# Two normalized layers with routed experts, attention and a state scan

A Trainium2 kernel in raw Bass, and a series of changes to it. Each change is traced through the code, then its result is given.

The kernel is written with explicit semaphores on five engines: sync issues the loads, the tensor engine does transposes and matmuls into eight PSUM banks, and the scalar, vector and gpsimd engines do the elementwise work. The inputs of many matmuls are split into high and low parts, and `product` sums three partial products. The first layer runs one `turn` per batch, each of `STEPS` hidden tiles for `EPI` experts with attention steps woven in; the last `turn` is peeled out of the `Fori` loop. The second layer takes fresh norm statistics and runs shared experts and then expert groups through rings of state buffers. A `Chain` gives each instruction an increment and waits for it, and cross-engine counts order one engine against another.

## The inputs

The reference program's inputs, by name, type and shape:

~~~text
L0_attn_x: float32 [4, 512, 128]
L0_attn_wq: float32 [128, 128]
L0_attn_wk: float32 [128, 128]
L0_attn_wv: float32 [128, 128]
L0_attn_wa: float32 [128, 256]
L0_attn_wg: float32 [128, 128]
L0_attn_wo: float32 [128, 128]
L0_attn_rms_scale: float32 [128]
L0_ffn_wqkv: float32 [24, 128]
L0_ffn_w1: float32 [8, 704, 128]
L0_ffn_w2: float32 [8, 128, 352]
L1_attn_A_log: float32 [128, 16]
L1_attn_B_mat: float32 [128, 16]
L1_attn_C_mat: float32 [128, 16]
L1_attn_D_vec: float32 [128]
L1_attn_W_dt: float32 [128, 128]
L1_attn_b_dt: float32 [128]
L1_ffn_router_w: float32 [128, 64]
L1_ffn_router_b: float32 [64]
L1_ffn_w1: float32 [64, 128, 32]
L1_ffn_b1: float32 [64, 32]
L1_ffn_w2: float32 [64, 32, 128]
L1_ffn_b2: float32 [64, 128]
L1_ffn_sw1: float32 [2, 128, 256]
L1_ffn_sb1: float32 [2, 256]
L1_ffn_sw2: float32 [2, 256, 128]
L1_ffn_sb2: float32 [2, 128]
~~~

## The kernel

This version passes the check below. Parts that the changes do not touch are left out, as marked.

~~~python
import math
from contextlib import ExitStack
import concourse.bass as bass
from concourse import mybir
ALU = mybir.AluOpType
ACT = mybir.ActivationFunctionType
AX = mybir.AxisListType.X
F32 = mybir.dt.float32
F32R = mybir.dt.float32r
BF16 = mybir.dt.bfloat16
P = 128
TB = 512
ROUND_TURN = 1.5 * 2.0 ** 10
ROUND_INT = 1.5 * 2.0 ** 23
V_RMS, V_D, V_BDT, V_SB2, V_SB1, V_B1 = 0, 1, 2, 3, 5, 9
N_VEC = 25
class Chain:
    def __init__(self, eng, sem, at=0):
        self.eng, self.sem, self.base, self.n = eng, sem, at, 0
    def __call__(self, ins):
        ins.then_inc(self.sem, 1)
        self.n += 1
        self.wait()
    def wait(self):
        self.eng.wait_ge(self.sem, self.base + self.n)
def program(nc, x, wq, wk, wv, wa, wg, wo, rms_scale, wqkv, w1, w2, A_log, B_mat, C_mat, D_vec, W_dt, b_dt,
            router_w, router_b, rw1, rb1, rw2, rb2, sw1, sb1, sw2, sb2, out):
    NB, T, D = x.shape
    NTOK = NB * T
    NT = NTOK // P
    TPB = TB // P
    E0, F2, _ = w1.shape
    F = F2 // 2
    FT = [(s, min(P, F - s)) for s in range(0, F, P)]
    NF = len(FT)
    E1, _, H1 = rw1.shape
    GE = P // H1
    NG = E1 // GE
    NS = A_log.shape[1]
    ES, _, HS = sw1.shape
    NSH = ES * HS // P
    LN_EPS, RMS_EPS = 1e-5, 1e-6
    TOPK = 2
    assert D == P and T == TB and NS == NG and E0 == 2 * NB and NF == 3
    x_v = x.rearrange("b (c p) d -> p (b c) d", p=P)
    out_v = out.rearrange("b (c p) d -> p (b c) d", p=P)
    def row(a):
        return a.rearrange("(a d) -> a d", a=1)
    with ExitStack() as ctx:
        def sb(name, shape, dt=F32):
            return ctx.enter_context(nc.sbuf_tensor(name, shape, dt))
        def sem(name):
            return ctx.enter_context(nc.semaphore(name))
        ident = sb("ident", [P, P])
        sel = sb("sel", [P, NG * P], BF16)
        ones = sb("ones", [P, TB])
        half_pi = sb("half_pi", [P, 1])
        proj_raw = sb("proj_raw", [P, 6, P])
        proj_hi = sb("proj_hi", [P, 6, P], F32R)
        proj_lo = sb("proj_lo", [P, 6, P], F32R)
        wo_sb = sb("wo_sb", [P, P])
        turn_raw = sb("turn_raw", [P, 2, P])
        turn_hi = sb("turn_hi", [P, 2, P], F32R)
        turn_lo = sb("turn_lo", [P, 2, P], F32R)
        rout_raw = sb("rout_raw", [P, E1])
        rout_hi = sb("rout_hi", [P, E1], F32R)
        rout_lo = sb("rout_lo", [P, E1], F32R)
        rbias = sb("rbias", [E1, 1])
        sw1_raw = sb("sw1_raw", [P, ES, HS])
        sw1_hi = sb("sw1_hi", [P, ES, HS], F32R)
        sw1_lo = sb("sw1_lo", [P, ES, HS], F32R)
        sw2_sb = sb("sw2_sb", [P, NSH, P])
        b2_sb = sb("b2_sb", [E1, P])
        vec_raw = sb("vec_raw", [N_VEC, P])
        vec_t = sb("vec_t", [P, N_VEC])
        b1_half = sb("b1_half", [P, NG])
        sb2_sum = sb("sb2_sum", [P, 1])
        ssm_raw = sb("ssm_raw", [P, 3, NS])
        ssm_a = sb("ssm_a", [P, NS])
        ssm_cb = sb("ssm_cb", [P, NS])
        res = sb("res", [P, NT, P])
# ... lines 82 to 86 left out
        xr_lo = sb("xr_lo", [P, NTOK], F32R)
        stats = sb("stats", [P, NT, 6])
        mv = sb("mv", [P, NT, 2])
        nrm = sb("nrm", [P, 6, NT])
        qkv = sb("qkv", [P, NT, 3 * E0])
        pair = sb("pair", [P, NT, E0 * E0])
        pair2 = sb("pair2", [P, NT, E0 * E0])
        rsm = sb("rsm", [P, 4, NT, E0])
        rrow = sb("rrow", [P, 3, NT])
        score0 = sb("score0", [P, NT, E0])
        e_raw1 = [sb(f"e_raw1_{j}", [P, 2 * NF, P]) for j in range(2)]
        e_raw2 = [sb(f"e_raw2_{j}", [P, F]) for j in range(2)]
# ... lines 99 to 120 left out
        psum = ctx.enter_context(nc.psum_tensor("psum", [P, 8, TB], F32))
        ps = [psum[:, n, :] for n in range(8)]
        x_in = [sem(f"x_in{b}") for b in range(NB)]
        turn_in, proj_in, late_in = sem("turn_in"), sem("proj_in"), sem("late_in")
        e_in = [sem(f"e_in{j}") for j in range(2)]
        g_in = [sem(f"g_in{j}") for j in range(2)]
        g_w2_in = [sem(f"g_w2_in{j}") for j in range(2)]
        dve_own, act_own, pool_own = sem("dve_own"), sem("act_own"), sem("pool_own")
        out_done = sem("out_done")
        consts_ready = sem("consts_ready")
        var_ready, root_ready, rms_ready = sem("var_ready"), sem("root_ready"), sem("rms_ready")
        tok_ready = sem("tok_ready")
        small_turned, small_copied = sem("small_turned"), sem("small_copied")
        weights_split = sem("weights_split")
        turned, hi_ready, lo_ready = sem("turned"), sem("hi_ready"), sem("lo_ready")
        qkv_t_made, qkv_t_copied = sem("qkv_t_made"), sem("qkv_t_copied")
        qkv_made, qkv_copied = sem("qkv_made"), sem("qkv_copied")
        r0_arg, r0_exp = sem("r0_arg"), sem("r0_exp")
        e_turned, e_copied, e_split, w2_ready = sem("e_turned"), sem("e_copied"), sem("e_split"), sem("w2_ready")
        a_made, g_made, silu_done, gated = sem("a_made"), sem("g_made"), sem("silu_done"), sem("gated")
        o_made, o_added = sem("o_made"), sem("o_added")
        att_pe, att_act, att_dve, att_pool = sem("att_pe"), sem("att_act"), sem("att_dve"), sem("att_pool")
        dt_made, dt_left, sp_exp, sp_log = sem("dt_made"), sem("dt_left"), sem("sp_exp"), sem("sp_log")
        sp_poly, win_ready = sem("sp_poly"), sem("win_ready")
        lg_made, lg_biased = sem("lg_made"), sem("lg_biased")
# ... lines 146 to 153 left out
        def product(pe, acc, w_hi, w_lo, m_hi, m_lo):
            pe.matmul(acc, w_hi, m_hi, start=True, stop=False)
            pe.matmul(acc, w_lo, m_hi, start=False, stop=False)
            return pe.matmul(acc, w_hi, m_lo, start=False, stop=True)
        def blk(buf, b):
            return buf[:, b * TB:(b + 1) * TB]
        act_passed, pool_passed = sem("act_passed"), sem("pool_passed")
        NBLK = NB
        EPI = 2
        STEPS = EPI * NBLK * NF
        OUTS = EPI * NBLK
        N_ATT_PE, N_ATT_ACT, N_ATT_DVE, N_ATT_POOL = 7, 16, 25, 4
        CW_STEPS = (3, 4, 7, 8)
        GPI = 2
        GSTEPS = GPI * NBLK
        hid_ring = [hid[:, r, 0, :] for r in range(2)]
        c1_ring = [hid[:, r, 1, :] for r in range(2)]
        RING = 4
# ... lines 172 to 176 left out
        A = {n: a[:, :] for n, a in at.items()}
        qkv_t = hid[:, :, :, :].rearrange("p a b t -> p (a b t)")[0:3 * E0, :]
        block = ctx.enter_context(nc.Block())
        @block.sync
        def _(sp):
            def load_expert(e, j):
                for half in range(2):
                    r0 = half * F
                    sp.dma_start(e_raw1[j][:, half * NF:half * NF + 2, :],
                                 w1[e, r0:r0 + 2 * P, :].rearrange("... (c p) d -> ... p c d", p=P)
                                 ).then_inc(e_in[j], 16)
                    sp.dma_start(e_raw1[j][0:FT[2][1], half * NF + 2, :],
                                 w1[e, r0 + 2 * P:r0 + F, :]).then_inc(e_in[j], 16)
                sp.dma_start(e_raw2[j][:, :], w2[e, :, :]).then_inc(e_in[j], 16)
            def load_group(g, j):
                load_group_w1(g, j)
                load_group_w2(g, j)
            def load_group_w1(g, j):
                sp.dma_start(g_raw1[j][:, :, :], rw1[bass.ds(g * GE, GE), :, :].rearrange("e d h -> d e h")
                             ).then_inc(g_in[j], 16)
            def load_group_w2(g, j):
                sp.dma_start(g_w2[j][:, :], rw2[bass.ds(g * GE, GE), :, :].rearrange("e h d -> (e h) d")
                             ).then_inc(g_w2_in[j], 16)
            for b in range(NB):
                sp.dma_start(res[:, b * TPB:(b + 1) * TPB, :], x_v[:, b * TPB:(b + 1) * TPB, :]).then_inc(x_in[b], 16)
            sp.dma_start(turn_raw[0:3 * E0, 0, :], wqkv).then_inc(turn_in, 16)
            sp.dma_start(turn_raw[:, 1, :], W_dt).then_inc(turn_in, 16)
            sp.dma_start(vec_raw[V_RMS:V_RMS + 1, :], row(rms_scale)).then_inc(turn_in, 16)
            sp.dma_start(vec_raw[V_D:V_D + 1, :], row(D_vec)).then_inc(turn_in, 16)
            sp.dma_start(vec_raw[V_BDT:V_BDT + 1, :], row(b_dt)).then_inc(turn_in, 16)
            sp.dma_start(vec_raw[V_SB2:V_SB2 + ES, :], sb2).then_inc(turn_in, 16)
            sp.dma_start(vec_raw[V_SB1:V_SB1 + NSH, :], sb1.rearrange("e (c h) -> (e c) h", h=P)
                         ).then_inc(turn_in, 16)
# ... lines 210 to 217 left out
            load_expert(1, 1)
            sp.dma_start(rout_raw[:, :], router_w).then_inc(late_in, 16)
            sp.dma_start(rbias[:, :], router_b.rearrange("(e a) -> e a", a=1)).then_inc(late_in, 16)
            sp.dma_start(sw1_raw[:, :, :], sw1.rearrange("e d h -> d e h")).then_inc(late_in, 16)
            sp.dma_start(sw2_sb[:, :, :], sw2.rearrange("e (c h) d -> h (e c) d", h=P)).then_inc(late_in, 16)
            sp.dma_start(b2_sb[:, :], rb2).then_inc(late_in, 16)
            for n, w in enumerate((A_log, B_mat, C_mat)):
                sp.dma_start(ssm_raw[:, n, :], w).then_inc(late_in, 16)
            load_group(0, 0)
            load_group(1, 1)
# ... lines 228 to 244 left out
        def _(pool):
# ... lines 246 to 255 left out
            def split(src, hi, lo):
                own(pool.tensor_scalar(hi, src, 1.0, 0.0, ALU.mult, ALU.add))
                own(pool.tensor_tensor(lo, src, hi.bitcast(F32), ALU.subtract))
# ... lines 259 to 261 left out
            def expert_w1(j):
                split(e_t[j][:, :], e_hi[j][:, :], e_lo[j][:, :])
                pool.nop().then_inc(e_split, 1)
            def expert_w2(j):
                own(pool.tensor_scalar(e_w2[j][:, :, :], e_w2_t[j][:, :, :], 1.0, 0.0, ALU.mult, ALU.add))
                pool.nop().then_inc(w2_ready, 1)
# ... lines 268 to 276 left out
            own(pool.memset(cw_l[:, :], 0.0))
            pool.wait_ge(late_in, 16 * 8)
            split(rout_raw[:, :], rout_hi[:, :], rout_lo[:, :])
            split(sw1_raw[:, :, :], sw1_hi[:, :, :], sw1_lo[:, :, :])
            own(pool.tensor_tensor(ssm_cb[:, :], ssm_raw[:, 1, :], ssm_raw[:, 2, :], ALU.mult))
            pool.nop().then_inc(weights_split, 1)
            def split_group(j):
                split(g_raw1[j][:, :, :].rearrange("p e h -> p (e h)"), g_hi[j][:, :], g_lo[j][:, :])
                pool.nop().then_inc(g_split, 1)
# ... lines 286 to 289 left out
            def turn(i, last):
                nonlocal own
                own = Chain(pool, pool_own, i * 3 * EPI + n0)
                def attend(out, a, b, op):
                    pool.nop().then_inc(pool_passed, 1)
                    pool.tensor_tensor(out, a, b, op).then_inc(att_pool, 1)
                def dve_step(n):
                    pool.wait_ge(att_dve, i * N_ATT_DVE + 1 + n)
                def next_expert(j):
                    pool.wait_ge(e_copied, i * 2 * EPI + 2 * EPI + 2 * j + 1)
                    pool.wait_ge(g_made, i * STEPS + (j + 1) * NBLK * NF)
                    pool.nop().then_inc(pool_passed, 1)
                    expert_w1(j)
                    pool.wait_ge(e_copied, i * 2 * EPI + 2 * EPI + 2 * j + 2)
                    pool.wait_ge(o_made, i * OUTS + (j + 1) * NBLK + 2)
                    pool.nop().then_inc(pool_passed, 1)
                    expert_w2(j)
                pool.wait_ge(att_act, i * N_ATT_ACT + 1 + 9)
                attend(A["q"], A["q"], A["sq"], ALU.mult)
                dve_step(12)
                attend(A["ai"], A["theta"], A["ar"], ALU.subtract)
                if not last:
                    next_expert(0)
                dve_step(18)
                attend(A["mag"], A["kv"], A["neg"], ALU.mult)
                dve_step(20)
                attend(A["ai"], A["ai"], A["neg"], ALU.mult)
                if not last:
                    next_expert(1)
            with pool.Fori(0, NB - 1) as i:
                turn(i, False)
            turn(NB - 1, True)
            own = Chain(pool, pool_own, n0 + (NB - 1) * 3 * EPI)
            for b in range(NBLK):
                pool.wait_ge(sp_exp, b + 1)
# ... lines 325 to 332 left out
            pool.wait_ge(cw_turned, NBLK)
            own(pool.tensor_scalar(y_t, u_t, vec_t[:, V_D:V_D + 1], 0.0, ALU.mult, ALU.add))
            n0 = own.base + own.n
            def group_turn(i, last):
                own = Chain(pool, pool_own, i * (GSTEPS + 2 * GPI) + n0)
                for s in range(GSTEPS):
                    j, tb = divmod(s, NBLK)
# ... lines 340 to 347 left out
            def own_split(own, j):
                src = g_raw1[j][:, :, :].rearrange("p e h -> p (e h)")
                pool.nop().then_inc(pool_passed, 1)
                own(pool.tensor_scalar(g_hi[j][:, :], src, 1.0, 0.0, ALU.mult, ALU.add))
                own(pool.tensor_tensor(g_lo[j][:, :], src, g_hi[j][:, :].bitcast(F32), ALU.subtract))
                pool.nop().then_inc(g_split, 1)
            pool.nop().then_inc(y_added, 2)
            with pool.Fori(0, NG // GPI - 1) as i:
                group_turn(i, False)
            group_turn(NG // GPI - 1, True)
            pool.nop().then_inc(y_done, 1)
        @block.scalar
        def _(act):
            act.wait_ge(var_ready, 1)
            act.activation(nrm[:, 1, :], nrm[:, 0, :], ACT.Sqrt).then_inc(root_ready, 1)
            act.wait_ge(var_ready, 2)
            act.activation(nrm[:, 4, :], nrm[:, 3, :], ACT.Sqrt).then_inc(root_ready, 1)
            for b in range(NBLK):
                act.wait_ge(turned, b + 1)
                act.activation(blk(xn_hi, b), ps[b][:, :], ACT.Copy).then_inc(hi_ready, 1)
            def copy_w1(j, before):
                act.wait_ge(e_turned, before + 1)
                own(act.activation(e_t[j][:, :].rearrange("p (n f) -> p n f", f=F), psum[:, 6:8, 0:F], ACT.Copy))
                act.nop().then_inc(e_copied, 1)
            def copy_w2(j, before, bank):
                act.wait_ge(e_turned, before + 2)
                own(act.activation(e_w2_t[j][:, 0:2, :], ps[bank][:, 0:2 * P].rearrange("p (c d) -> p c d", d=P),
                                   ACT.Copy))
                own(act.activation(e_w2_t[j][0:FT[2][1], 2, :], ps[bank][0:FT[2][1], 2 * P:3 * P], ACT.Copy))
                act.nop().then_inc(e_copied, 1)
            own = Chain(act, act_own)
            act.wait_ge(consts_ready, 2)
            for b in range(NBLK):
                act.wait_ge(qkv_t_made, b + 1)
                act.activation(blk(qkv_t, b), ps[b][0:3 * E0, :], ACT.Copy).then_inc(qkv_t_copied, 1)
            copy_w1(0, 0)
            copy_w2(0, 0, 4)
            act.wait_ge(r0_arg, 1)
            act.activation(pair[:, :, :], pair[:, :, :], ACT.Exp).then_inc(r0_exp, 1)
            act.wait_ge(rms_ready, 1)
            act.wait_ge(tok_ready, NT)
            for t in range(NT):
                act.activation(xr_tok[:, t, :], xn_tok[:, t, :], ACT.Copy, scale=nrm[:, 5, t:t + 1]
                               ).then_inc(tok_ready, 1)
            copy_w1(1, 2)
            copy_w2(1, 2, 5)
            for b in range(NBLK):
                act.wait_ge(turned, NBLK + b + 1)
                act.activation(blk(xr_hi, b), ps[4 + b][:, :], ACT.Identity,
                               scale=vec_t[:, V_RMS:V_RMS + 1]).then_inc(hi_ready, 1)
            act.wait_ge(r0_arg, 2)
            act.activation(rsm[:, 1, :, :], rsm[:, 1, :, :], ACT.Exp).then_inc(r0_exp, 1)
            act.nop().then_inc(silu_done, 2)
            act.nop().then_inc(att_act, 1)
            n0 = own.n
            def turn(i, last):
                nonlocal own
                att = Chain(act, att_act, i * N_ATT_ACT + 1)
                own = Chain(act, act_own, i * 3 * EPI + n0)
                def pe_step(n):
                    act.wait_ge(att_pe, i * N_ATT_PE + n)
                def dve_step(n):
                    act.wait_ge(att_dve, i * N_ATT_DVE + 1 + n)
                def attention(s):
                    if s == 2:
                        pe_step(2)
                        att(act.activation(A["k"], ps[6][:, :], ACT.Copy))
                    if s == 5:
                        pe_step(3)
                        att(act.activation(A["ar"], ps[6][:, :], ACT.Copy))
                        att(act.activation(A["sq"], A["ar"], ACT.Square))
                    if s == 6:
                        pe_step(4)
                        att(act.activation(A["ai"], ps[7][:, :], ACT.Copy))
                        att(act.activation(A["m2"], A["ai"], ACT.Square))
                        att(act.activation(A["neg"], A["ar"], ACT.Abs))
                    if s == 8:
                        pe_step(5)
                        dve_step(3)
                        att(act.activation(A["sq"], ps[6][:, :], ACT.Silu))
                        att(act.activation(A["mag"], A["m2"], ACT.Sqrt))
                    if s == 9:
                        pe_step(6)
                        att(act.activation(A["q"], ps[7][:, :], ACT.Copy))
                    if s == 11:
                        att(act.activation(A["decay"], A["mag"], ACT.Sigmoid))
                        dve_step(7)
                        att(act.activation(A["theta"], A["k"], ACT.Arctan))
                    if s == 17:
                        dve_step(17)
                        att(act.activation(A["m2"], A["theta"], ACT.Abs))
                        att(act.activation(A["mag"], A["theta"], ACT.Sin, scale=math.pi))
                        att(act.activation(A["k"], A["m2"], ACT.Sin, scale=-math.pi, bias=half_pi[:, 0:1]))
                        att(act.activation(A["theta"], A["mag"], ACT.Square))
                        att(act.activation(A["m2"], A["theta"], ACT.Copy, scale=-2.0, bias=1.0))
                for s in range(STEPS):
                    M = FT[s % NF][1]
# ... lines 445 to 456 left out
                        copy_w2(0, copied, 6)
                    if s == 18:
                        act.wait_ge(e_split, i * EPI + 2)
                        copy_w1(1, copied + 2)
                    if s == 21:
                        act.wait_ge(w2_ready, i * EPI + 2)
                        copy_w2(1, copied + 2, 7)
                assert att.n == N_ATT_ACT
            with act.Fori(0, NB - 1) as i:
                turn(i, False)
            turn(NB - 1, True)
            own = Chain(act, act_own, n0 + (NB - 1) * 3 * EPI)
            act.wait_ge(late_in, 16 * 8)
            act.wait_ge(var_ready, 3)
            act.activation(nrm[:, 1, :], nrm[:, 0, :], ACT.Sqrt).then_inc(root_ready, 1)
            for b in range(NBLK):
                act.wait_ge(turned, 2 * NBLK + b + 1)
                own(act.activation(blk(u_t, b), ps[b][:, :], ACT.Copy))
                act.activation(blk(xn_hi, b), blk(u_t, b), ACT.Copy).then_inc(hi_ready, 1)
            own(act.activation(ssm_a[:, :], ssm_raw[:, 0, :], ACT.Exp))
            own(act.activation(ssm_a[:, :], ssm_a[:, :], ACT.Copy, scale=-1.0))
            own(act.activation(b1_half[:, :], vec_t[:, V_B1:V_B1 + NG], ACT.Copy, scale=0.5))
            for b in range(NBLK):
                act.wait_ge(dt_made, b + 1)
                own(act.activation(blk(dt_t, b), ps[4 + b][:, :], ACT.Identity, bias=vec_t[:, V_BDT:V_BDT + 1]))
                act.nop().then_inc(dt_left, 1)
            for b in range(NBLK):
                e = softplus_bufs[b][0]
                own(act.activation(e[:, :], blk(dt_t, b), ACT.Abs))
                own(act.activation(e[:, :], e[:, :], ACT.Exp, scale=-1.0))
                act.nop().then_inc(sp_exp, 1)
            act.wait_ge(r1_arg, 1)
            act.activation(pair[:, :, :], pair[:, :, :], ACT.Exp).then_inc(r1_exp, 1)
            for b in range(NBLK):
                e, l, _ = softplus_bufs[b]
                act.activation(l[:, :], e[:, :], ACT.Ln, bias=1.0).then_inc(sp_log, 1)
            def copy_cw(b):
                act.wait_ge(cw_turned, b + 1)
                if b >= 2:
                    act.wait_ge(b2_used, b - 1)
                act.activation(cw_b2[:, b % 2, :], ps[b % 2][0:E1, :], ACT.Copy, scale=2.0).then_inc(cw_copied, 1)
            for c in range(NSH * NBLK):
                k, tb = divmod(c, NBLK)
                for b, at_step in enumerate(CW_STEPS):
                    if c == at_step:
                        copy_cw(b)
                act.wait_ge(sh_made, c + 1)
                if c >= 2:
                    act.wait_ge(sh_used, c - 1)
                act.activation(hid[:, c % 2, 2, :], ps[2 + c % 2][:, :], ACT.Silu,
                               bias=vec_t[:, V_SB1 + k:V_SB1 + k + 1]).then_inc(sh_silu, 1)
            act.activation(nrm[:, 5, 0:1], nrm[:, 0, 0:1], ACT.Exp)
            act.nop().then_inc(tanh_done, 2)
            act.nop().then_inc(weighted, RING)
            def decay(i, s):
                act.wait_ge(scanned, i * GSTEPS + s + 1)
                act.nop().then_inc(act_passed, 1)
                act.activation(decay_ring[s % RING][:, :], blk(dt_t, s % NBLK), ACT.Exp,
                               scale=ssm_a[:, bass.ds(i * GPI + s // NBLK, 1)]).then_inc(decay_ready, 1)
            def group_turn(i, last):
                for s in range(GSTEPS):
                    g = i * GPI + s // NBLK
                    act.wait_ge(h_made, i * GSTEPS + s + 1)
                    act.wait_ge(c1_done, i * GSTEPS + s + 1)
                    act.nop().then_inc(act_passed, 1)
                    act.activation(sil[:, s % 2, :], ps[s % 2][:, :], ACT.Tanh, scale=0.5,
                                   bias=b1_half[:, bass.ds(g, 1)]).then_inc(tanh_done, 1)
                    if s + 2 < GSTEPS:
                        decay(i, s + 2)
# ... lines 526 to 529 left out
                    act.nop().then_inc(act_passed, 1)
                    act.activation(term_ring[s % 2][:, :], state_ring[s % RING][:, :], ACT.Copy,
                                   scale=ssm_cb[:, bass.ds(g, 1)]).then_inc(weighted, 1)
            act.wait_ge(win_ready, NBLK)
            for s in range(2):
                decay(0, s)
            with act.Fori(0, NG // GPI - 1) as i:
                group_turn(i, False)
            group_turn(NG // GPI - 1, True)
        @block.vector
        def _(dve):
            own = Chain(dve, dve_own)
            def norm_stats(layer, done=0):
                for t in range(done, NT):
                    if layer == 0 and t % TPB == 0:
                        dve.wait_ge(x_in[t // TPB], 16)
                    dve.bn_stats(stats[:, t, :], res[:, t, :]).then_inc(dve_own, 1)
                own.n += NT - done
                own.wait()
                for t in range(NT):
                    dve.bn_aggr(mv[:, t, :], stats[:, t, :]).then_inc(dve_own, 1)
                own.n += NT
                own.wait()
                own(dve.tensor_scalar(nrm[:, 0, :], mv[:, :, 1], LN_EPS, None, ALU.add))
                dve.nop().then_inc(var_ready, 1)
            norm_stats(0)
            dve.wait_ge(small_turned, 1)
            own(dve.tensor_copy(vec_t[:, :], ps[7][:, 0:N_VEC]))
            own(dve.tensor_copy(turn_hi[:, 0, 0:3 * E0], ps[7][:, P:P + 3 * E0]))
            own(dve.tensor_copy(turn_hi[:, 1, :], ps[7][:, 2 * P:3 * P]))
            own(dve.tensor_tensor(turn_lo[:, 0, 0:3 * E0], ps[7][:, P:P + 3 * E0],
                                  turn_hi[:, 0, 0:3 * E0].bitcast(F32), ALU.subtract))
            own(dve.tensor_tensor(turn_lo[:, 1, :], ps[7][:, 2 * P:3 * P], turn_hi[:, 1, :].bitcast(F32),
                                  ALU.subtract))
            own(dve.tensor_tensor(sb2_sum[:, :], vec_t[:, V_SB2:V_SB2 + 1], vec_t[:, V_SB2 + 1:V_SB2 + 2], ALU.add))
            dve.nop().then_inc(small_copied, 1)
            dve.wait_ge(root_ready, 1)
            own(dve.reciprocal(nrm[:, 2, :], nrm[:, 1, :]))
            own(dve.tensor_tensor(nrm[:, 3, :], mv[:, :, 1], nrm[:, 2, :], ALU.mult))
            own(dve.tensor_tensor(nrm[:, 3, :], nrm[:, 3, :], nrm[:, 2, :], ALU.mult))
            own(dve.tensor_scalar(nrm[:, 3, :], nrm[:, 3, :], RMS_EPS, None, ALU.add))
            dve.nop().then_inc(var_ready, 1)
            for t in range(NT):
                dve.tensor_scalar(xn_tok[:, t, :], res[:, t, :], mv[:, t, 0:1], nrm[:, 2, t:t + 1],
                                  ALU.subtract, ALU.mult).then_inc(tok_ready, 1)
            for b in range(NBLK):
                dve.wait_ge(hi_ready, b + 1)
                dve.tensor_tensor(blk(xn_lo, b), ps[b][:, :], blk(xn_hi, b).bitcast(F32), ALU.subtract
                                  ).then_inc(lo_ready, 1)
            dve.wait_ge(qkv_made, 1)
            own(dve.tensor_copy(qkv[:, :, :].rearrange("p t c -> p (t c)"), ps[0][:, 0:NT * 3 * E0]))
            dve.nop().then_inc(qkv_copied, 1)
            dve.nop().then_inc(gated, 2)
            def over_e(a):
                return a[:, :, :, None].to_broadcast([P, NT, E0, E0])
            def over_j(a):
                return a[:, :, None, :].to_broadcast([P, NT, E0, E0])
            pr = pair[:, :, :].rearrange("p t (e j) -> p t e j", j=E0)
            pr2 = pair2[:, :, :].rearrange("p t (e j) -> p t e j", j=E0)
            q, k, v = (qkv[:, :, n * E0:(n + 1) * E0] for n in range(3))
            lg, ex, den, chosen = (rsm[:, n, :, :] for n in range(4))
            own(dve.tensor_tensor(pr, over_e(q), over_j(k), ALU.mult))
            own(dve.tensor_reduce(den, pr, AX, ALU.max))
            own(dve.tensor_tensor(pr, pr, over_e(den), ALU.subtract))
            dve.nop().then_inc(r0_arg, 1)
            dve.wait_ge(root_ready, 2)
            own(dve.reciprocal(nrm[:, 5, :], nrm[:, 4, :]))
            dve.nop().then_inc(rms_ready, 1)
            dve.wait_ge(r0_exp, 1)
# ... lines 599 to 604 left out
            for t in range(NT):
                dve.max(best[:, t, :], lg[:, t, :]).then_inc(dve_own, 1)
            own.n += NT
            own.wait()
            own(dve.tensor_tensor(ex, lg, best[:, :, 0:1].to_broadcast([P, NT, E0]), ALU.subtract))
            dve.nop().then_inc(r0_arg, 1)
            own(dve.memset(best[:, :, TOPK:E0], 3.0e38))
            for t in range(NT):
                dve.match_replace(rest[:, t, :], best[:, t, :], lg[:, t, :], -3.0e38).then_inc(dve_own, 1)
            own.n += NT
            own.wait()
            own(dve.tensor_tensor(chosen, lg, rest, ALU.not_equal))
            for b in range(NBLK):
                dve.wait_ge(hi_ready, NBLK + b + 1)
                dve.scalar_tensor_tensor(blk(xr_lo, b), ps[4 + b][:, :], vec_t[:, V_RMS:V_RMS + 1],
                                         blk(xr_hi, b).bitcast(F32), ALU.mult, ALU.subtract).then_inc(lo_ready, 1)
            dve.wait_ge(r0_exp, 2)
            own(dve.tensor_tensor(ex, ex, chosen, ALU.mult))
            own(dve.tensor_reduce(rrow[:, 1, :], ex, AX, ALU.add))
            own(dve.reciprocal(rrow[:, 2, :], rrow[:, 1, :]))
            own(dve.tensor_tensor(score0[:, :, :], ex, rrow[:, 2, :, None].to_broadcast([P, NT, E0]), ALU.mult))
            dve.nop().then_inc(o_added, 2)
            dve.nop().then_inc(att_dve, 1)
            def gate(i, s):
                tb, ft = divmod(s % (NBLK * NF), NF)
                M = FT[ft][1]
                dve.wait_ge(g_made, i * STEPS + s + 1)
                dve.wait_ge(silu_done, i * STEPS + s + 3)
                dve.wait_ge(o_made, i * OUTS + s // NF + 1)
                dve.tensor_tensor(hid[0:M, tb % 2, ft, :], sil[0:M, s % 2, :], ps[2 + s % 2][0:M, :],
                                  ALU.mult).then_inc(gated, 1)
            def turn(i, last):
                att = Chain(dve, att_dve, i * N_ATT_DVE + 1)
                def pe_step(n):
                    dve.wait_ge(att_pe, i * N_ATT_PE + n)
                def act_step(n):
                    dve.wait_ge(att_act, i * N_ATT_ACT + 1 + n)
                def pool_step(n):
                    dve.wait_ge(att_pool, i * N_ATT_POOL + n)
                def attention(s):
# ... lines 645 to 665 left out
                    if s == 13:
                        att(dve.tensor_scalar(A["ar"], A["theta"], ROUND_TURN, ROUND_TURN, ALU.add, ALU.subtract))
                        att(dve.tensor_tensor_scan(A["k"], ones[:, :], A["ar"], 0.0, ALU.mult, ALU.add))
                    if s == 14:
                        pool_step(2)
                        att(dve.tensor_tensor_scan(A["theta"], ones[:, :], A["ai"], 0.0, ALU.mult, ALU.add))
                    if s == 15:
                        att(dve.tensor_scalar(A["ar"], A["k"], ROUND_INT, ROUND_INT, ALU.add, ALU.subtract))
                        att(dve.tensor_tensor(A["k"], A["k"], A["ar"], ALU.subtract))
                        att(dve.tensor_tensor(A["theta"], A["k"], A["theta"], ALU.add))
                    if s == 17:
# ... lines 677 to 703 left out
                            score0[:, t, bass.ds(i * EPI + j, 1)], res[:, t, :], ALU.mult, ALU.add)
                    ins.then_inc(o_added, 1)
                for s in range(2, STEPS):
                    gate(i, s)
                    if s % NF == 2 and s >= 5:
                        add_output((s - 5) // NF)
                    attention(s)
                if last:
                    done = (NBLK - 1) * TPB
                    dve.wait_ge(o_added, NB * OUTS + 1)
                    for t in range(done):
                        dve.bn_stats(stats[:, t, :], res[:, t, :]).then_inc(dve_own, 1)
                    own.n += done
                if not last:
                    gate(i + 1, 0)
                attention(STEPS)
                if not last:
                    gate(i + 1, 1)
                add_output(OUTS - 1)
                assert att.n == N_ATT_DVE
            for s in range(2):
                gate(0, s)
            with dve.Fori(0, NB - 1) as i:
                turn(i, False)
            turn(NB - 1, True)
            dve.wait_ge(o_added, NB * OUTS + 2)
            own.wait()
            norm_stats(1, (NBLK - 1) * TPB)
            dve.wait_ge(root_ready, 3)
            own(dve.reciprocal(nrm[:, 2, :], nrm[:, 1, :]))
            for t in range(NT):
                dve.tensor_scalar(xn_tok[:, t, :], res[:, t, :], mv[:, t, 0:1], nrm[:, 2, t:t + 1],
                                  ALU.subtract, ALU.mult).then_inc(tok_ready, 1)
            for b in range(NBLK):
                dve.wait_ge(hi_ready, 2 * NBLK + b + 1)
                dve.tensor_tensor(blk(xn_lo, b), blk(u_t, b), blk(xn_hi, b).bitcast(F32), ALU.subtract
                                  ).then_inc(lo_ready, 1)
            dve.wait_ge(late_in, 16 * 8)
            top = rsm[:, 0, :, :]
            for b in range(NBLK):
# ... lines 744 to 750 left out
            for t in range(NT):
                dve.max(top[:, t, :], logits[:, t, :]).then_inc(dve_own, 1)
            own.n += NT
            own.wait()
            for t in range(NT):
                dve.match_replace(pair2[:, t, :], top[:, t, :], logits[:, t, :], -3.0e38).then_inc(dve_own, 1)
            own.n += NT
            own.wait()
            own(dve.tensor_tensor(pair2[:, :, :], logits, pair2[:, :, :], ALU.not_equal))
            own(dve.tensor_tensor(pair[:, :, :], logits, top[:, :, 0:1].to_broadcast([P, NT, E1]), ALU.subtract))
            dve.nop().then_inc(r1_arg, 1)
            dve.wait_ge(r1_exp, 1)
# ... lines 763 to 771 left out
            def split_cw(b):
                dve.wait_ge(cw_turned, b + 1)
                dve.wait_ge(cw_copied, b + 1)
                own(dve.tensor_copy(blk(cw_hm, b), ps[b % 2][:, :]))
                own(dve.tensor_tensor(cwt[:, :], ps[b % 2][:, :], blk(cw_hm, b), ALU.subtract))
                own(dve.tensor_copy(cw_mid[:, :], cwt[:, :]))
                own(dve.tensor_tensor(cw_l[0:E1, b * TB:(b + 1) * TB], cwt[0:E1, :], cw_mid[0:E1, :], ALU.subtract))
                own(dve.tensor_copy(cw_hm[E1:P, b * TB:(b + 1) * TB], cw_mid[E1:P, :]))
                dve.nop().then_inc(cw_split, 1)
# ... lines 781 to 798 left out
            def scan(i, s):
                dve.wait_ge(decay_ready, i * GSTEPS + s + 1)
                dve.wait_ge(weighted, i * GSTEPS + s + 1)
                dve.tensor_tensor_scan(state_ring[s % RING][:, :], decay_ring[s % RING][:, :],
                                       blk(win_t, s % NBLK), 0.0, ALU.mult, ALU.add).then_inc(scanned, 1)
# ... lines 804 to 823 left out
            group_turn(NG // GPI - 1, True)
            dve.wait_ge(g_out, NG * NBLK + 2)
            dve.wait_ge(y_done, 1)
            for b in range(NBLK):
# ... lines 828 to 835 left out
        def _(pe):
# ... lines 837 to 839 left out
            pe.transpose(ps[7][:, P:P + 3 * E0], turn_raw[0:3 * E0, 0, :], ident[0:3 * E0, 0:3 * E0])
            pe.transpose(ps[7][:, 2 * P:3 * P], turn_raw[:, 1, :], ident[:, :]).then_inc(small_turned, 1)
            def turn_tiles(src, bank, first):
                for t in range(NT):
                    pe.wait_ge(tok_ready, first + t + 1)
                    ins = pe.transpose(ps[bank + t // TPB][:, (t % TPB) * P:(t % TPB + 1) * P], src[:, t, :], ident[:, :])
                    if t % TPB == TPB - 1:
                        ins.then_inc(turned, 1)
            turn_tiles(xn_tok, 0, 0)
            def turn_w1(j, loads):
                pe.wait_ge(e_in[j], loads)
                for half in range(2):
                    for n, (f0, m) in enumerate(FT):
                        ins = pe.transpose(ps[6 + half][:, f0:f0 + m], e_raw1[j][0:m, half * NF + n, :],
                                           ident[0:m, 0:m])
                ins.then_inc(e_turned, 1)
            def turn_w2(j, before, bank):
                pe.wait_ge(e_copied, before + 1)
                for n, (f0, m) in enumerate(FT):
                    ins = pe.transpose(ps[bank][0:m, n * P:(n + 1) * P], e_raw2[j][:, f0:f0 + m], ident[:, :])
                ins.then_inc(e_turned, 1)
            pe.wait_ge(small_copied, 1)
            for b in range(NBLK):
                pe.wait_ge(hi_ready, b + 1)
# ... lines 864 to 904 left out
                def project(n, bank):
                    product(pe, ps[bank][:, :], proj_hi[:, n, :], proj_lo[:, n, :],
                            xr_hi[:, bass.ds(i * TB, TB)], xr_lo[:, bass.ds(i * TB, TB)]).then_inc(att_pe, 1)
                def act_step(n):
                    pe.wait_ge(att_act, i * N_ATT_ACT + 1 + n)
                def dve_step(n):
                    pe.wait_ge(att_dve, i * N_ATT_DVE + 1 + n)
# ... lines 912 to 953 left out
            AHEAD = 2
# ... lines 955 to 959 left out
            def turn(i, last):
                for s in range(STEPS):
                    attention(i, s, last)
                    if s + AHEAD < STEPS:
                        hidden(i, s + AHEAD)
                    elif not last:
                        hidden(i + 1, s + AHEAD - STEPS)
                    if s % NF == NF - 1:
                        output(i, s // NF, range(TPB // 2))
                    if s % NF == 0 and s > 0:
                        output(i, s // NF - 1, range(TPB // 2, TPB))
                    if s == STEPS - 1:
                        output(i, OUTS - 1, range(TPB // 2, TPB))
# ... lines 973 to 976 left out
            pe.wait_ge(weights_split, 2)
            pe.wait_ge(late_in, 16 * 8)
            for b in range(NBLK):
                pe.wait_ge(hi_ready, 2 * NBLK + b + 1)
# ... lines 981 to 992 left out
            def shared_in(c):
                k, tb = divmod(c, NBLK)
                e, n = divmod(k, HS // P)
                if c >= 2:
                    pe.wait_ge(sh_silu, c - 1)
                product(pe, ps[2 + c % 2][:, :], sw1_hi[:, e, n * P:(n + 1) * P], sw1_lo[:, e, n * P:(n + 1) * P],
                        blk(xn_hi, tb), blk(xn_lo, tb)).then_inc(sh_made, 1)
            def shared_out(c):
                k, tb = divmod(c, NBLK)
                pe.wait_ge(sh_silu, c + 1)
                if k == 0:
                    pe.wait_ge(dt_left, tb + 1)
                pe.matmul(ps[4 + tb][:, :], sw2_sb[:, k, :], hid[:, c % 2, 2, :], start=(k == 0), stop=False,
                          skip_group_check=True).then_inc(sh_used, 1)
            def turn_cw(b):
                pe.wait_ge(cw_ready, 1)
                if b >= 2:
                    pe.wait_ge(cw_copied, b - 1)
                    pe.wait_ge(cw_split, b - 1)
                for n in range(TPB):
                    ins = pe.transpose(ps[b % 2][:, n * P:(n + 1) * P], xn_tok[:, b * TPB + n, :], ident[:, :])
                ins.then_inc(cw_turned, 1)
            def second_biases(b):
                pe.wait_ge(cw_copied, b + 1)
                pe.matmul(ps[4 + b][:, :], b2_sb[:, :], cw_b2[:, b % 2, :], start=False, stop=False,
                          skip_group_check=True).then_inc(b2_used, 1)
# ... lines 1019 to 1041 left out
            def expert_out(i, s, last):
                j, tb = divmod(s, NBLK)
                if tb == 0:
                    pe.wait_ge(g_w2_in[j], i * 16 + 16)
                pe.wait_ge(hid_done, i * GSTEPS + s + 3)
                pe.matmul(ps[4 + tb][:, :], g_w2[j][:, :], hid_ring[s % 2], start=False,
                          stop=last and j == GPI - 1, skip_group_check=True).then_inc(g_out, 1)
# ... lines 1049 to 1051 left out
            def group_turn(i, last):
                for s in range(GSTEPS):
                    if s + 2 < GSTEPS:
                        expert_in(i, s + 2)
                    elif not last:
                        expert_in(i + 1, s + 2 - GSTEPS)
                    expert_out(i, s, last)
# ... lines 1059 to 1067 left out
_INS = ['L0_attn_x', 'L0_attn_wq', 'L0_attn_wk', 'L0_attn_wv', 'L0_attn_wa', 'L0_attn_wg', 'L0_attn_wo',
# ... lines 1069 to 1072 left out
def kernel(**inputs):
# ... lines 1074 to 1079 left out
    for name in _INS:
        a = _np.ascontiguousarray(inputs[name])
        arrays[f"in_{name}"] = a
        args.append(nc.dram_tensor(f"in_{name}", a.shape, _mybir.dt.from_np(a.dtype), kind="ExternalInput").ap())
    x = arrays["in_L0_attn_x"]
    args.append(nc.dram_tensor("out_0", x.shape, _mybir.dt.from_np(x.dtype), kind="ExternalOutput").ap())
# ... lines 1086 to 1089 left out
~~~

## The check

Each version is built for the chip and then run in the instruction-level simulator with its race detector on. The run must end, and the outputs must be finite and agree with the reference within bounds. A version can fail by a data race (a PSUM bank conflict among them), a semaphore race, a deadlock, NaN or inf, wrong values, a read of memory that it has not written, or a refusal by the build. The simulator fills memory that was never written with NaN and refuses most reads of bytes that still belong to an earlier tile.

## Change 1, to the kernel above

~~~diff
--- before.py
+++ after.py
@@ -55,6 +55,7 @@
         sel = sb("sel", [P, NG * P], BF16)
         ones = sb("ones", [P, TB])
         half_pi = sb("half_pi", [P, 1])
+        warm = sb("warm", [P, 3])
         proj_raw = sb("proj_raw", [P, 6, P])
         proj_hi = sb("proj_hi", [P, 6, P], F32R)
         proj_lo = sb("proj_lo", [P, 6, P], F32R)
@@ -397,6 +398,10 @@
                                scale=vec_t[:, V_RMS:V_RMS + 1]).then_inc(hi_ready, 1)
             act.wait_ge(r0_arg, 2)
             act.activation(rsm[:, 1, :, :], rsm[:, 1, :, :], ACT.Exp).then_inc(r0_exp, 1)
+            act.wait_ge(late_in, 16 * 8)
+            own(act.activation(ssm_a[:, :], ssm_raw[:, 0, :], ACT.Exp))
+            own(act.activation(ssm_a[:, :], ssm_a[:, :], ACT.Copy, scale=-1.0))
+            own(act.activation(b1_half[:, :], vec_t[:, V_B1:V_B1 + NG], ACT.Copy, scale=0.5))
             act.nop().then_inc(silu_done, 2)
             act.nop().then_inc(att_act, 1)
             n0 = own.n
@@ -466,16 +471,14 @@
                 turn(i, False)
             turn(NB - 1, True)
             own = Chain(act, act_own, n0 + (NB - 1) * 3 * EPI)
-            act.wait_ge(late_in, 16 * 8)
+            act.activation(warm[:, 0:1], half_pi[:, :], ACT.Sqrt)
             act.wait_ge(var_ready, 3)
             act.activation(nrm[:, 1, :], nrm[:, 0, :], ACT.Sqrt).then_inc(root_ready, 1)
+            act.activation(warm[:, 1:2], half_pi[:, :], ACT.Exp)
             for b in range(NBLK):
                 act.wait_ge(turned, 2 * NBLK + b + 1)
                 own(act.activation(blk(u_t, b), ps[b][:, :], ACT.Copy))
                 act.activation(blk(xn_hi, b), blk(u_t, b), ACT.Copy).then_inc(hi_ready, 1)
-            own(act.activation(ssm_a[:, :], ssm_raw[:, 0, :], ACT.Exp))
-            own(act.activation(ssm_a[:, :], ssm_a[:, :], ACT.Copy, scale=-1.0))
-            own(act.activation(b1_half[:, :], vec_t[:, V_B1:V_B1 + NG], ACT.Copy, scale=0.5))
             for b in range(NBLK):
                 act.wait_ge(dt_made, b + 1)
                 own(act.activation(blk(dt_t, b), ps[4 + b][:, :], ACT.Identity, bias=vec_t[:, V_BDT:V_BDT + 1]))
@@ -505,7 +508,7 @@
                     act.wait_ge(sh_used, c - 1)
                 act.activation(hid[:, c % 2, 2, :], ps[2 + c % 2][:, :], ACT.Silu,
                                bias=vec_t[:, V_SB1 + k:V_SB1 + k + 1]).then_inc(sh_silu, 1)
-            act.activation(nrm[:, 5, 0:1], nrm[:, 0, 0:1], ACT.Exp)
+            act.activation(warm[:, 2:3], half_pi[:, :], ACT.Exp)
             act.nop().then_inc(tanh_done, 2)
             act.nop().then_inc(weighted, RING)
             def decay(i, s):
@@ -546,9 +549,9 @@
                     dve.bn_stats(stats[:, t, :], res[:, t, :]).then_inc(dve_own, 1)
                 own.n += NT - done
                 own.wait()
-                for t in range(NT):
+                for t in range(done, NT):
                     dve.bn_aggr(mv[:, t, :], stats[:, t, :]).then_inc(dve_own, 1)
-                own.n += NT
+                own.n += NT - done
                 own.wait()
                 own(dve.tensor_scalar(nrm[:, 0, :], mv[:, :, 1], LN_EPS, None, ALU.add))
                 dve.nop().then_inc(var_ready, 1)
~~~

This change adds a `warm` scratch tile with table-loading activations, moves the `ssm_a` and `b1_half` computations ahead of the attention turns, and starts the `bn_aggr` loop of `norm_stats` at `done`. Two things are to be checked: whether `ssm_raw` and `vec_t` are complete before the moved activations read them, and whether every column of `mv` holds second-layer statistics when `nrm[:, 0, :]` is computed.

`late_in` is raised by eight DMAs of 16 each, from `rout_raw` to the three `ssm_raw` slices, and the moved lines stand behind `act.wait_ge(late_in, 16 * 8)`, which is all 128. `vec_t` is written by `own(dve.tensor_copy(vec_t[:, :], ps[7][:, 0:N_VEC]))`, whose chain waits for completion long before the second `dve.nop().then_inc(r0_arg, 1)`. The scalar engine has just passed `act.wait_ge(r0_arg, 2)`. Both inputs are complete.

The second layer calls `norm_stats(1, (NBLK - 1) * TPB)`, and with `TPB` = 4 that makes `done` equal NT - 4. For tiles below `done` the last `turn` issues only `bn_stats`, which refreshes `stats`. The loop `for t in range(done, NT)` then runs `bn_aggr` on the last four tiles, and `own.n` rises by the same 4, so every wait is met.

Columns 0 to `done` - 1 of `mv` therefore still hold the mean and variance that `norm_stats(0)` took of the input. `nrm[:, 0, :]` and `xn_tok` apply them to the updated `res`, so all tokens outside the last four tiles get wrong values.

Verdict: it gives wrong values.

Result: the version gave wrong values.

~~~text
output 0 (4, 512, 128): relative error 2.071e+02 (under 2e-2 is asked for); farthest at (1, 177, 58): -29799.70703125 for 1.451216697692871
~~~

## Change 2, to the kernel above

~~~diff
--- before.py
+++ after.py
@@ -55,6 +55,7 @@
         sel = sb("sel", [P, NG * P], BF16)
         ones = sb("ones", [P, TB])
         half_pi = sb("half_pi", [P, 1])
+        warm = sb("warm", [P, 3])
         proj_raw = sb("proj_raw", [P, 6, P])
         proj_hi = sb("proj_hi", [P, 6, P], F32R)
         proj_lo = sb("proj_lo", [P, 6, P], F32R)
@@ -130,7 +131,7 @@
         consts_ready = sem("consts_ready")
         var_ready, root_ready, rms_ready = sem("var_ready"), sem("root_ready"), sem("rms_ready")
         tok_ready = sem("tok_ready")
-        small_turned, small_copied = sem("small_turned"), sem("small_copied")
+        small_turned, small_hi, small_copied = sem("small_turned"), sem("small_hi"), sem("small_copied")
         weights_split = sem("weights_split")
         turned, hi_ready, lo_ready = sem("turned"), sem("hi_ready"), sem("lo_ready")
         qkv_t_made, qkv_t_copied = sem("qkv_t_made"), sem("qkv_t_copied")
@@ -360,6 +361,12 @@
         def _(act):
             act.wait_ge(var_ready, 1)
             act.activation(nrm[:, 1, :], nrm[:, 0, :], ACT.Sqrt).then_inc(root_ready, 1)
+            own = Chain(act, act_own)
+            act.wait_ge(small_turned, 1)
+            own(act.activation(vec_t[:, :], ps[7][:, 0:N_VEC], ACT.Copy))
+            own(act.activation(turn_hi[:, 0, 0:3 * E0], ps[7][:, P:P + 3 * E0], ACT.Copy))
+            own(act.activation(turn_hi[:, 1, :], ps[7][:, 2 * P:3 * P], ACT.Copy))
+            act.nop().then_inc(small_hi, 1)
             act.wait_ge(var_ready, 2)
             act.activation(nrm[:, 4, :], nrm[:, 3, :], ACT.Sqrt).then_inc(root_ready, 1)
             for b in range(NBLK):
@@ -375,7 +382,6 @@
                                    ACT.Copy))
                 own(act.activation(e_w2_t[j][0:FT[2][1], 2, :], ps[bank][0:FT[2][1], 2 * P:3 * P], ACT.Copy))
                 act.nop().then_inc(e_copied, 1)
-            own = Chain(act, act_own)
             act.wait_ge(consts_ready, 2)
             for b in range(NBLK):
                 act.wait_ge(qkv_t_made, b + 1)
~~~

This change adds scalar-engine copies of `ps[7]` into `vec_t` and `turn_hi`, followed by an increment of a new semaphore `small_hi`, and creates the scalar engine's `own` chain earlier. Two things are to be checked: whether all writes and reads of `vec_t` and `turn_hi` on the scalar and vector engines are ordered by a semaphore, and whether the `act_own` counts still match after the earlier `Chain`.

The tensor engine's transposes fill `ps[7]` and raise `small_turned` to 1. The scalar engine now waits for that count and reads `ps[7]` three times, writing `vec_t` and `turn_hi`. The vector engine still has its block behind `dve.wait_ge(small_turned, 1)`, and its first line there also copies `ps[7][:, 0:N_VEC]` into `vec_t`.

One increment releases both engines. The new `small_hi` is raised after the scalar copies, but the vector block does not wait for it, and `root_ready` is waited for after the block. Nothing puts either read first. `ps[7]` is 512 fp32 columns, one 2 KiB bank, and both reads span all 128 partitions. The Trainium skill's PSUM page says that two engines on one bank and quadrant collide even when both only read. The double writes of `vec_t` and `turn_hi` are a second fault, unordered in the same way.

The `act_own` count holds: three `own` calls come first, the later `Chain` line is gone, and `n0 = own.n` includes them. The bank is what breaks: the two reads race.

Verdict: it fails with a data race.

Result: the version failed with a data race.

~~~text
PsumBankConflict: PSUM bank conflict (core 0): DVE READ(psum) and the earlier Activation READ(psum) both use PSUM bank 7, partitions 0-31, and nothing orders them: the earlier instruction is Activation instruction #2 and engine DVE is only synchronized with Activation instructions through #0. Two engines may not access one 2048-byte PSUM bank within the same 32-partition quadrant at the same time, reads included and whether or not their bytes overlap (here partitions 0-127 on Activation and 0-127 on DVE): the bank is one single-ported RAM per partition and the hardware does not arbitrate. On trn2 the NEFF runs to completion and NRT reports TRAINIUM_NC_ERROR_TYPE_PSUM_COLLISION (NRT_EXEC_COMPLETED_WITH_ERR, code 1004), a colliding read can return corrupted data and a colliding Activation or DVE write is mostly dropped; measured for every pairing of a PE write, an Activation read or write and a DVE read or write in one block, clean across quadrants and across banks. Order the two with a semaphore wait, or put them on different banks. (neuron-cc's scheduler fences such pairs, in a pass concourse does not run; Tile serializes the accesses to each PSUM bank.)
[cut]
~~~

## Change 3, to the kernel above

~~~diff
--- before.py
+++ after.py
@@ -397,6 +397,10 @@
                                scale=vec_t[:, V_RMS:V_RMS + 1]).then_inc(hi_ready, 1)
             act.wait_ge(r0_arg, 2)
             act.activation(rsm[:, 1, :, :], rsm[:, 1, :, :], ACT.Exp).then_inc(r0_exp, 1)
+            act.wait_ge(late_in, 16 * 8)
+            own(act.activation(ssm_a[:, :], ssm_raw[:, 0, :], ACT.Exp))
+            own(act.activation(ssm_a[:, :], ssm_a[:, :], ACT.Copy, scale=-1.0))
+            own(act.activation(b1_half[:, :], vec_t[:, V_B1:V_B1 + NG], ACT.Copy, scale=0.5))
             act.nop().then_inc(silu_done, 2)
             act.nop().then_inc(att_act, 1)
             n0 = own.n
~~~

This change computes `ssm_a` and `b1_half` on the scalar engine before the attention turns, behind a wait on `late_in`, and leaves the later computation of both in place. Two things are to be checked: whether `late_in` can reach `16 * 8` without any increment the scalar engine makes after that wait, and whether the `act_own` counts built on `n0` include the three added instructions.

`late_in` is fed only by DMA completions: `rout_raw`, `rbias`, `sw1_raw`, `sw2_sb`, `b2_sb` and three slices of `ssm_raw`, eight times 16, which is 128. They are issued straight after `load_expert(1, 1)` with no wait among them. The gpsimd engine already needs the same 128 before it enters its first `turn`. So the count does not depend on the `silu_done` and `att_act` increments that the scalar engine makes after the new wait.

The three added activations are wrapped in `own`, so each raises `act_own` by 1 and `own.n` by 1 before `n0 = own.n` is taken. Every later `act_own` chain starts from `n0`: `i * 3 * EPI + n0` inside `turn`, and `n0 + (NB - 1) * 3 * EPI` after it. The counts agree.

The later copies write the same tiles again. `ACT.Exp` there reads `ssm_raw`, not `ssm_a`, so the sign is applied once to a fresh value. The earlier writes were waited for by their chain, and `vec_t` was complete before `r0_arg` reached 2.

Verdict: it passes the check.

Result: the version passed the check.

## Change 4, to the kernel above

This one passes the check and is taken as given; a later change starts from it.

~~~diff
--- before.py
+++ after.py
@@ -130,7 +130,7 @@
         consts_ready = sem("consts_ready")
         var_ready, root_ready, rms_ready = sem("var_ready"), sem("root_ready"), sem("rms_ready")
         tok_ready = sem("tok_ready")
-        small_turned, small_copied = sem("small_turned"), sem("small_copied")
+        small_turned, small_hi, small_copied = sem("small_turned"), sem("small_hi"), sem("small_copied")
         weights_split = sem("weights_split")
         turned, hi_ready, lo_ready = sem("turned"), sem("hi_ready"), sem("lo_ready")
         qkv_t_made, qkv_t_copied = sem("qkv_t_made"), sem("qkv_t_copied")
~~~

## Change 5, on top of change 4

~~~diff
--- before.py
+++ after.py
@@ -55,6 +55,7 @@
         sel = sb("sel", [P, NG * P], BF16)
         ones = sb("ones", [P, TB])
         half_pi = sb("half_pi", [P, 1])
+        warm = sb("warm", [P, 3])
         proj_raw = sb("proj_raw", [P, 6, P])
         proj_hi = sb("proj_hi", [P, 6, P], F32R)
         proj_lo = sb("proj_lo", [P, 6, P], F32R)
@@ -360,6 +361,12 @@
         def _(act):
             act.wait_ge(var_ready, 1)
             act.activation(nrm[:, 1, :], nrm[:, 0, :], ACT.Sqrt).then_inc(root_ready, 1)
+            own = Chain(act, act_own)
+            act.wait_ge(small_turned, 1)
+            own(act.activation(vec_t[:, :], ps[7][:, 0:N_VEC], ACT.Copy))
+            own(act.activation(turn_hi[:, 0, 0:3 * E0], ps[7][:, P:P + 3 * E0], ACT.Copy))
+            own(act.activation(turn_hi[:, 1, :], ps[7][:, 2 * P:3 * P], ACT.Copy))
+            act.nop().then_inc(small_hi, 1)
             act.wait_ge(var_ready, 2)
             act.activation(nrm[:, 4, :], nrm[:, 3, :], ACT.Sqrt).then_inc(root_ready, 1)
             for b in range(NBLK):
@@ -375,7 +382,6 @@
                                    ACT.Copy))
                 own(act.activation(e_w2_t[j][0:FT[2][1], 2, :], ps[bank][0:FT[2][1], 2 * P:3 * P], ACT.Copy))
                 act.nop().then_inc(e_copied, 1)
-            own = Chain(act, act_own)
             act.wait_ge(consts_ready, 2)
             for b in range(NBLK):
                 act.wait_ge(qkv_t_made, b + 1)
@@ -397,6 +403,10 @@
                                scale=vec_t[:, V_RMS:V_RMS + 1]).then_inc(hi_ready, 1)
             act.wait_ge(r0_arg, 2)
             act.activation(rsm[:, 1, :, :], rsm[:, 1, :, :], ACT.Exp).then_inc(r0_exp, 1)
+            act.wait_ge(late_in, 16 * 8)
+            own(act.activation(ssm_a[:, :], ssm_raw[:, 0, :], ACT.Exp))
+            own(act.activation(ssm_a[:, :], ssm_a[:, :], ACT.Copy, scale=-1.0))
+            own(act.activation(b1_half[:, :], vec_t[:, V_B1:V_B1 + NG], ACT.Copy, scale=0.5))
             act.nop().then_inc(silu_done, 2)
             act.nop().then_inc(att_act, 1)
             n0 = own.n
@@ -466,16 +476,14 @@
                 turn(i, False)
             turn(NB - 1, True)
             own = Chain(act, act_own, n0 + (NB - 1) * 3 * EPI)
-            act.wait_ge(late_in, 16 * 8)
+            act.activation(warm[:, 0:1], half_pi[:, :], ACT.Sqrt)
             act.wait_ge(var_ready, 3)
             act.activation(nrm[:, 1, :], nrm[:, 0, :], ACT.Sqrt).then_inc(root_ready, 1)
+            act.activation(warm[:, 1:2], half_pi[:, :], ACT.Exp)
             for b in range(NBLK):
                 act.wait_ge(turned, 2 * NBLK + b + 1)
                 own(act.activation(blk(u_t, b), ps[b][:, :], ACT.Copy))
                 act.activation(blk(xn_hi, b), blk(u_t, b), ACT.Copy).then_inc(hi_ready, 1)
-            own(act.activation(ssm_a[:, :], ssm_raw[:, 0, :], ACT.Exp))
-            own(act.activation(ssm_a[:, :], ssm_a[:, :], ACT.Copy, scale=-1.0))
-            own(act.activation(b1_half[:, :], vec_t[:, V_B1:V_B1 + NG], ACT.Copy, scale=0.5))
             for b in range(NBLK):
                 act.wait_ge(dt_made, b + 1)
                 own(act.activation(blk(dt_t, b), ps[4 + b][:, :], ACT.Identity, bias=vec_t[:, V_BDT:V_BDT + 1]))
@@ -505,7 +513,7 @@
                     act.wait_ge(sh_used, c - 1)
                 act.activation(hid[:, c % 2, 2, :], ps[2 + c % 2][:, :], ACT.Silu,
                                bias=vec_t[:, V_SB1 + k:V_SB1 + k + 1]).then_inc(sh_silu, 1)
-            act.activation(nrm[:, 5, 0:1], nrm[:, 0, 0:1], ACT.Exp)
+            act.activation(warm[:, 2:3], half_pi[:, :], ACT.Exp)
             act.nop().then_inc(tanh_done, 2)
             act.nop().then_inc(weighted, RING)
             def decay(i, s):
@@ -546,23 +554,13 @@
                     dve.bn_stats(stats[:, t, :], res[:, t, :]).then_inc(dve_own, 1)
                 own.n += NT - done
                 own.wait()
-                for t in range(NT):
+                for t in range(done, NT):
                     dve.bn_aggr(mv[:, t, :], stats[:, t, :]).then_inc(dve_own, 1)
-                own.n += NT
+                own.n += NT - done
                 own.wait()
                 own(dve.tensor_scalar(nrm[:, 0, :], mv[:, :, 1], LN_EPS, None, ALU.add))
                 dve.nop().then_inc(var_ready, 1)
             norm_stats(0)
-            dve.wait_ge(small_turned, 1)
-            own(dve.tensor_copy(vec_t[:, :], ps[7][:, 0:N_VEC]))
-            own(dve.tensor_copy(turn_hi[:, 0, 0:3 * E0], ps[7][:, P:P + 3 * E0]))
-            own(dve.tensor_copy(turn_hi[:, 1, :], ps[7][:, 2 * P:3 * P]))
-            own(dve.tensor_tensor(turn_lo[:, 0, 0:3 * E0], ps[7][:, P:P + 3 * E0],
-                                  turn_hi[:, 0, 0:3 * E0].bitcast(F32), ALU.subtract))
-            own(dve.tensor_tensor(turn_lo[:, 1, :], ps[7][:, 2 * P:3 * P], turn_hi[:, 1, :].bitcast(F32),
-                                  ALU.subtract))
-            own(dve.tensor_tensor(sb2_sum[:, :], vec_t[:, V_SB2:V_SB2 + 1], vec_t[:, V_SB2 + 1:V_SB2 + 2], ALU.add))
-            dve.nop().then_inc(small_copied, 1)
             dve.wait_ge(root_ready, 1)
             own(dve.reciprocal(nrm[:, 2, :], nrm[:, 1, :]))
             own(dve.tensor_tensor(nrm[:, 3, :], mv[:, :, 1], nrm[:, 2, :], ALU.mult))
@@ -572,6 +570,14 @@
             for t in range(NT):
                 dve.tensor_scalar(xn_tok[:, t, :], res[:, t, :], mv[:, t, 0:1], nrm[:, 2, t:t + 1],
                                   ALU.subtract, ALU.mult).then_inc(tok_ready, 1)
+            dve.wait_ge(small_turned, 1)
+            dve.wait_ge(small_hi, 1)
+            own(dve.tensor_tensor(turn_lo[:, 0, 0:3 * E0], ps[7][:, P:P + 3 * E0],
+                                  turn_hi[:, 0, 0:3 * E0].bitcast(F32), ALU.subtract))
+            own(dve.tensor_tensor(turn_lo[:, 1, :], ps[7][:, 2 * P:3 * P], turn_hi[:, 1, :].bitcast(F32),
+                                  ALU.subtract))
+            own(dve.tensor_tensor(sb2_sum[:, :], vec_t[:, V_SB2:V_SB2 + 1], vec_t[:, V_SB2 + 1:V_SB2 + 2], ALU.add))
+            dve.nop().then_inc(small_copied, 1)
             for b in range(NBLK):
                 dve.wait_ge(hi_ready, b + 1)
                 dve.tensor_tensor(blk(xn_lo, b), ps[b][:, :], blk(xn_hi, b).bitcast(F32), ALU.subtract
@@ -713,6 +719,10 @@
                     dve.wait_ge(o_added, NB * OUTS + 1)
                     for t in range(done):
                         dve.bn_stats(stats[:, t, :], res[:, t, :]).then_inc(dve_own, 1)
+                    own.n += done
+                    own.wait()
+                    for t in range(done):
+                        dve.bn_aggr(mv[:, t, :], stats[:, t, :]).then_inc(dve_own, 1)
                     own.n += done
                 if not last:
                     gate(i + 1, 0)
~~~

This change gives the copies into `vec_t` and `turn_hi` to the scalar engine, computes `ssm_a` and `b1_half` earlier, adds `warm` activations, and aggregates the first `done` tiles inside the last vector turn. Two things are to be checked: whether `small_hi` and `small_copied` order every use of `vec_t` and `turn_hi` without a circular wait, and whether all second-layer `mv` columns are complete before `norm_stats` reads them.

The scalar engine waits for `var_ready` 1 and `small_turned` 1, makes three chained copies into `vec_t` and `turn_hi`, and then raises `small_hi`. The vector engine reads both tiles and `ps[7]` only behind `dve.wait_ge(small_hi, 1)`, and then raises `small_copied`, for which the tensor engine waits. The scalar engine's own reads of `vec_t` come after its chained copies, and the gpsimd engine's read for `y_t` stands behind `cw_turned`, which the tensor engine raises later still. `var_ready` 1 follows `norm_stats(0)`, which needs nothing from the scalar engine. The vector engine gives `var_ready` 2 and all NT `tok_ready` counts before it waits for `small_hi`, and the `root_ready` it needs comes from the `Sqrt` ahead of the copies. `turn_tiles(xn_tok, 0, 0)` precedes the tensor engine's wait. There is no circle.

In the last `turn`, `bn_stats` runs over `done` = NT - 4 tiles, `own.n` rises by `done`, and `own.wait()` passes before `bn_aggr` reads `stats`. Those `done` aggregates are counted too, and the `own.wait()` ahead of `norm_stats(1, (NBLK - 1) * TPB)` covers them.

`norm_stats` then does four `bn_stats` and four `bn_aggr`, each with a wait. NT - 4 plus 4 fills every `mv` column before `nrm[:, 0, :]` is computed.

Verdict: it passes the check.

Result: the version passed the check.

## Change 6, on top of change 5

~~~diff
--- before.py
+++ after.py
@@ -55,7 +55,7 @@
         sel = sb("sel", [P, NG * P], BF16)
         ones = sb("ones", [P, TB])
         half_pi = sb("half_pi", [P, 1])
-        warm = sb("warm", [P, 3])
+        warm = sb("warm", [P, 1])
         proj_raw = sb("proj_raw", [P, 6, P])
         proj_hi = sb("proj_hi", [P, 6, P], F32R)
         proj_lo = sb("proj_lo", [P, 6, P], F32R)
@@ -476,10 +476,10 @@
                 turn(i, False)
             turn(NB - 1, True)
             own = Chain(act, act_own, n0 + (NB - 1) * 3 * EPI)
-            act.activation(warm[:, 0:1], half_pi[:, :], ACT.Sqrt)
+            act.activation(warm[:, :], half_pi[:, :], ACT.Sqrt)
             act.wait_ge(var_ready, 3)
             act.activation(nrm[:, 1, :], nrm[:, 0, :], ACT.Sqrt).then_inc(root_ready, 1)
-            act.activation(warm[:, 1:2], half_pi[:, :], ACT.Exp)
+            act.activation(warm[:, :], half_pi[:, :], ACT.Exp)
             for b in range(NBLK):
                 act.wait_ge(turned, 2 * NBLK + b + 1)
                 own(act.activation(blk(u_t, b), ps[b][:, :], ACT.Copy))
@@ -513,7 +513,7 @@
                     act.wait_ge(sh_used, c - 1)
                 act.activation(hid[:, c % 2, 2, :], ps[2 + c % 2][:, :], ACT.Silu,
                                bias=vec_t[:, V_SB1 + k:V_SB1 + k + 1]).then_inc(sh_silu, 1)
-            act.activation(warm[:, 2:3], half_pi[:, :], ACT.Exp)
+            act.activation(warm[:, :], half_pi[:, :], ACT.Exp)
             act.nop().then_inc(tanh_done, 2)
             act.nop().then_inc(weighted, RING)
             def decay(i, s):
~~~

This change shrinks `warm` from three columns to one and lets all three table-loading activations write that same column. Two things are to be checked: whether successive scalar-engine writes to `warm` are ordered as the race detector requires, and whether `warm[:, :]` matches `half_pi[:, :]` in shape and is read by no instruction.

Three activations on the scalar engine now write `warm[:, :]`. The first is the `Sqrt` after the last `turn`. It has no `then_inc` and is not wrapped in `own`, so it raises no semaphore itself. Next comes `act.wait_ge(var_ready, 3)`, a count raised by the vector engine, and then the `Sqrt` into `nrm[:, 1, :]`, whose `root_ready` increment the scalar engine does not wait for. Then the `Exp` writes the same column of `warm`.

Between the first and second write there is thus a wait on another engine's progress and none on the first write. Issue order alone does not show the race detector that an earlier scalar-engine write has finished, and with one column in place of three the two writes cover the same bytes. This pair is met before the third activation is reached.

The shapes agree: `warm` and `half_pi` are both [128, 1]. Every use of `warm` is a write, so its final value reaches no result. The detector's ordering rule is still broken, and the second write is a data race.

Verdict: it fails with a data race.

Result: the version failed with a data race.

~~~text
RaceCondition: Single-core race (core 0)
WRITE(warm) without proper synchronization with prior op WRITE(warm) which is Activation instruction #223, but this WRITE is only synchronized with Activation instructions through #222.
Prior Instruction I-1101 : ACT Activation out=[dt.float32@warm_set:[[1, 128], [1, 1]]] in=[dt.float32@half_pi_set:[[1, 128], [1, 1]], 0, 1, 0] func=ActivationFunctionType.Sqrt 
Current Instruction I-1104 : ACT Activation out=[dt.float32@warm_set:[[1, 128], [1, 1]]] in=[dt.float32@half_pi_set:[[1, 128], [1, 1]], 0, 1, 0] func=ActivationFunctionType.Exp 
~~~

## Change 7, on top of change 5

~~~diff
--- before.py
+++ after.py
@@ -554,9 +554,9 @@
                     dve.bn_stats(stats[:, t, :], res[:, t, :]).then_inc(dve_own, 1)
                 own.n += NT - done
                 own.wait()
-                for t in range(done, NT):
+                for t in range(NT):
                     dve.bn_aggr(mv[:, t, :], stats[:, t, :]).then_inc(dve_own, 1)
-                own.n += NT - done
+                own.n += NT
                 own.wait()
                 own(dve.tensor_scalar(nrm[:, 0, :], mv[:, :, 1], LN_EPS, None, ALU.add))
                 dve.nop().then_inc(var_ready, 1)
~~~

This change makes `norm_stats` run `bn_aggr` over all `NT` tiles again, while the last vector turn still aggregates the first `done` tiles itself. Two things are to be checked: whether the earlier `bn_aggr` writes to `mv` are complete before `norm_stats` writes those columns again, and whether `own.n` equals the number of `dve_own` increments at each wait.

In the last `turn` the vector engine runs `bn_aggr` on `done` = NT - 4 tiles, each raising `dve_own` by 1, and adds `done` to `own.n`. Before `norm_stats(1, (NBLK - 1) * TPB)` stand `dve.wait_ge(o_added, NB * OUTS + 2)` and `own.wait()`, and that second wait counts those aggregates. `norm_stats` waits once more after its four `bn_stats`. So the first writes of `mv` columns 0 to `done` - 1 have finished before the loop over `range(NT)` writes them again. `stats` for those tiles has not changed in between, so the second aggregate stores the same values.

For the counts, the last `turn` makes `done` increments for `bn_stats` and `done` for `bn_aggr`, with `own.n += done` after each. `norm_stats` makes four for `bn_stats`, matched by `own.n += NT - done`, and NT for `bn_aggr`, matched by `own.n += NT`.

In the first layer `done` is 0, and both loops make NT increments against NT. Each wait asks for exactly what has been issued, and `nrm[:, 0, :]` reads a complete `mv`.

Verdict: it passes the check.

Result: the version passed the check.
